# A change to a kernel

A Trainium2 kernel in raw Bass. Each change is traced through the code before it is run; then its result is given, and at the end why.

## The inputs

From the reference program:

~~~python
kernel_name = 'mk_xattn_seq_d4_seqx_r4_80d237'
~~~

The reference program's inputs, by name, type and shape:

~~~text
x: float32 [4, 512, 512]
ctx_2048: float32 [4, 512, 512]
mask_Bx1xSxS2_ff0: float32 [4, 1, 512, 512]
mask_1x1xSxS2_fc1: float32 [1, 1, 512, 512]
mask_Bx1xSxS2_ff1: float32 [4, 1, 512, 512]
L0_xattn_Wq: float32 [512, 512]
L0_xattn_bq: float32 [512]
L0_xattn_Wk: float32 [512, 128]
L0_xattn_bk: float32 [128]
L0_xattn_Wv: float32 [512, 128]
L0_xattn_bv: float32 [128]
L0_xattn_Wo: float32 [512, 512]
L0_xattn_bo: float32 [512]
L0_xattn_gamma: float32 [512]
L0_xattn_beta: float32 [512]
L1_xattn_ln1_s: float32 [512]
L1_xattn_ln1_b: float32 [512]
L1_xattn_w_qkv: float32 [512, 1536]
L1_xattn_b_qkv: float32 [1536]
L1_xattn_w_ao: float32 [512, 512]
L1_xattn_b_ao: float32 [512]
L1_xattn_ln2_s: float32 [512]
L1_xattn_ln2_b: float32 [512]
L1_xattn_w_q: float32 [512, 512]
L1_xattn_b_q: float32 [512]
L1_xattn_w_kv: float32 [512, 1024]
L1_xattn_b_kv: float32 [1024]
L1_xattn_w_co: float32 [512, 512]
L1_xattn_b_co: float32 [512]
L1_xattn_ln3_s: float32 [512]
L1_xattn_ln3_b: float32 [512]
L1_xattn_w1: float32 [512, 2048]
L1_xattn_b1: float32 [2048]
L1_xattn_w2: float32 [2048, 512]
L1_xattn_b2: float32 [512]
L2_xattn_ln1_w: float32 [512]
L2_xattn_ln1_b: float32 [512]
L2_xattn_ln2_w: float32 [512]
L2_xattn_ln2_b: float32 [512]
L2_xattn_maa_x: float32 [512]
L2_xattn_maa_w1: float32 [512, 160]
L2_xattn_maa_w2: float32 [5, 32, 512]
L2_xattn_maa_stack: float32 [1, 5, 512]
L2_xattn_time_decay: float32 [512]
L2_xattn_td_w1: float32 [512, 64]
L2_xattn_td_w2: float32 [64, 512]
L2_xattn_u: float32 [32, 16, 1]
L2_xattn_Wr: float32 [512, 512]
L2_xattn_Wk: float32 [512, 512]
L2_xattn_Wv: float32 [512, 512]
L2_xattn_Wg: float32 [512, 512]
L2_xattn_Wo: float32 [512, 512]
L2_xattn_gn_w: float32 [512]
L2_xattn_gn_b: float32 [512]
L2_xattn_ffn_maa_k: float32 [512]
L2_xattn_ffn_maa_r: float32 [512]
L2_xattn_Wfk: float32 [512, 512]
L2_xattn_Wfr: float32 [512, 512]
L2_xattn_Wfv: float32 [512, 512]
L3_xattn_ln1_w: float32 [512]
L3_xattn_ln1_b: float32 [512]
L3_xattn_ln2_w: float32 [512]
L3_xattn_ln2_b: float32 [512]
L3_xattn_maa_x: float32 [512]
L3_xattn_maa_w1: float32 [512, 160]
L3_xattn_maa_w2: float32 [5, 32, 512]
L3_xattn_maa_stack: float32 [5, 512]
L3_xattn_time_decay: float32 [512]
L3_xattn_decay_w1: float32 [512, 64]
L3_xattn_decay_w2: float32 [64, 512]
L3_xattn_faaaa: float32 [32, 16]
L3_xattn_Wr: float32 [512, 512]
L3_xattn_Wk: float32 [512, 512]
L3_xattn_Wv: float32 [512, 512]
L3_xattn_Wg: float32 [512, 512]
L3_xattn_Wo: float32 [512, 512]
L3_xattn_gn_w: float32 [512]
L3_xattn_gn_b: float32 [512]
L3_xattn_ffn_maa_k: float32 [512]
L3_xattn_ffn_maa_r: float32 [512]
L3_xattn_ffn_Wk: float32 [512, 512]
L3_xattn_ffn_Wr: float32 [512, 512]
L3_xattn_ffn_Wv: float32 [512, 512]
~~~

## The kernel

This version passes the check below. Parts that the changes do not touch are left out, as marked.

~~~python
from contextlib import ExitStack
import concourse.bass as bass
from concourse import mybir
F32 = mybir.dt.float32
F32R = mybir.dt.float32r
ALU = mybir.AluOpType
ACT = mybir.ActivationFunctionType
AX = mybir.AxisListType
P = 128
B, L, H = 4, 512, 512
C = H // P
FFN = 4
WSLOTS = 3
RING = 3
RING0 = 4
OBANK = 7
LAG = 2
PSLOTS = LAG + 1
# ... lines 19 to 31 left out
SMALL_MAA, SMALL_TD1, SMALL_TD2 = 0, C * 160, C * 224
HEADS = 8
HS = 16
BLOCK = 8
NB = L // BLOCK
# ... lines 37 to 39 left out
    def reach(self, *label):
        self.count += 1
        assert label not in self.marks, label
        self.marks[label] = self.count
        return self.sem, 1
    def when(self, *label):
        return self.sem, (self.known[label] if self.known is not None else 1)
# ... lines 47 to 49 left out
    def take(self, *label):
        self.labels.append(label)
        n = len(self.labels) - 1
        return RING0 + n % RING, self.labels[n - RING] if n >= RING else None
    def bank(self, *label):
        return RING0 + (self.known[label] if self.known is not None else 0) % RING
SIGNALS = ['tile_ready', 'scores_ready', 'context_ready', 'mlp_ready', 'fresh_ready',
           'act_emptied', 'dve_emptied', 'exp_done', 'act_done', 'scores_taken', 'dve_done', 'inverse_done',
           'pool_done', 'normalised']
LOADS = ['x_in', 'xT_in', 'ctx_in', 'rows_in', 'mask0_in', 'mask1_in', 'mask2_in', 's0_in', 'mixers_in', 'stack0', 'stack1', 'x_stored']
def build(nc, a, known, samples=B):
    base = -(-nc.sbuf_base // 32) * 32
    top = nc.sbuf_usable_end
    def place(name, shape, offset, dt=F32):
        n = 1
        for s in shape[1:]:
            n *= s
        assert base + offset + 4 * n <= top, (name, offset + 4 * n)
        return nc.alloc_sbuf_tensor_at(name, shape, dt, offset=base + offset), offset + -(-4 * n // 32) * 32
    at = 0
    x, at = place('x', [P, C, H], at)
    ctxT, at = place('ctxT', [P, C, L], at)
    wring, at = place('wring', [P, WSLOTS, C * H], at)
    maskA, at = place('maskA', [P, C, L], at)
    maskB, at = place('maskB', [P, C, L], at)
    neg, at = place('neg', [P, C, L], at)
    khi0, _ = place('khi0', [P, L], at - 4 * C * L, F32R)
    klo0, _ = place('klo0', [P, L], at - 4 * (C - 1) * L, F32R)
    cols, at = place('cols', [P, C * len(VECTORS)], at)
    scaled, at = place('scaled', [P, 3 * C], at)
    ident, at = place('ident', [P, P], at)
    head_sum, at = place('head_sum', [P, P], at)
    centre, at = place('centre', [P, P], at)
    masks, at = place('masks', [P, 16], at)
    stats, at = place('stats', [P, C, 6], at)
    moments, at = place('moments', [P, C, 2], at)
    rstd, at = place('rstd', [P, C], at)
    varep, at = place('varep', [P, C], at)
    minus_half, at = place('minus_half', [P, 32], at)
    top_common = at
    rows, at = place('rows', [P, NROWS, H], at)
    srcT, at = place('srcT', [P, C, L], at)
    v1, at = place('v1', [P, C, H], at)
    v0, _ = place('v0', [P, C, 8, 32], at - 8192)
    oT, at = place('oT', [P, C, L], at)
    probs, at = place('probs', [P, PSLOTS, C, L], at)
    xn, _ = place('xn', [P, C, H], at - 4 * PSLOTS * C * L)
    pT, at = place('pT', [P, 4, C, L], at)
    hidden, _ = place('hidden', [P, C, L], at - 4 * (4 + PSLOTS - 1) * C * L)
    hidden_hi, _ = place('hidden_hi', [P, 2, C, L], at - 4 * 4 * C * L, F32R)
    hidden_lo, _ = place('hidden_lo', [P, 2, C, L], at - 4 * 2 * C * L, F32R)
    mlp_w, _ = place('mlp_w', [P, 2, 2, C * H], at, F32R)
    qstack, at = place('qstack', [96, 2, 4, L], at, F32R)
    kstack, at = place('kstack', [96, 2, 4, L], at, F32R)
    split, at = place('split', [P, 2, L], at)
    hi, at = place('hi', [P, 4, L], at, F32R)
    lo, at = place('lo', [P, 4, L], at, F32R)
    row_max, at = place('row_max', [P, PSLOTS, C], at)
    row_sum, at = place('row_sum', [P, PSLOTS, C], at)
    row_inv, at = place('row_inv', [P, PSLOTS, C], at)
    at = top_common
    xa, at = place('xa', [P, C, L + 1], at)
    sx, at = place('sx', [P, C, L], at)
    mix, at = place('mix', [P, 4, C, L], at)
    xn2, _ = place('xn2', [P, C, H], at - 16 * C * L)
    low_z = at
    ffn_w, at = place('ffn_w', [P, 2, 2, C * H], at, F32R)
    low_act = at
    act_hi, at = place('act_hi', [P, 3, C, L], at, F32R)
    act_lo, _ = place('act_lo', [P, 4, C, L], low_z - 16 * C * L, F32R)
    zstack, over = place('zstack', [96, 5, L], low_z, F32R)
    tdh, over = place('tdh', [64, L], over)
    decay, over = place('decay', [P, C, L], low_z + 8 * C * H)
# ... lines 123 to 145 stand in the diff
    rk1, at = place('rk1', [P, L // 2], at)
# ... lines 147 to 153 stand in the diff
    rk2, over = place('rk2', [P, 2, L // 4, 2], over)
    rk0, over = place('rk0', [P, L], over)
    yn, _ = place('yn', [P, C, L], top_common)
    low_sx = top_common + 4 * C * (L + 1)
    low_sx = -(-low_sx // 32) * 32
    entry, over = place('entry', [P, NB, HS], low_sx)
    y_tok, over = place('y_tok', [P, C, P], over)
    recT, _ = place('recT', [P, C, L], low_z - 16 * C * L)
    with ExitStack() as stack:
        ps = stack.enter_context(nc.psum_tensor('ps', [P, 8, 512], F32))
        sems = {n: stack.enter_context(nc.semaphore(n)) for n in SIGNALS + LOADS + [f'w{i}' for i in range(WSLOTS)]}
        setup_in = stack.enter_context(nc.semaphore('setup_in'))
        sig = {n: Signal(sems[n], (known or {}).get(n)) for n in SIGNALS}
        ring = Ring((known or {}).get('ring'))
        S = sig
        tile_ready, act_emptied, dve_emptied = S['tile_ready'], S['act_emptied'], S['dve_emptied']
        act_done, dve_done, pool_done = S['act_done'], S['dve_done'], S['pool_done']
        def col(name, c):
            return cols[:, COL[name] + c:COL[name] + c + 1]
# ... lines 173 to 194 left out
        def take(pe, *label):
            bank, before = ring.take(*label)
            if before is not None:
                evac_wait(pe, before)
            return ps[:, bank, :]
        uses = {b: n for n, b in enumerate(BLOCKS)}
        def weights(name):
            return wring[:, uses[name] % WSLOTS, :]
# ... lines 203 to 206 left out
        def load_weights(sp, upto, freed):
            while loaded[0] <= uses[upto]:
                n = loaded[0]
                sp.wait_ge(*freed(BLOCKS[n - WSLOTS]))
                sp.dma_start(wring[:, n % WSLOTS, :], a['blocks'][n]).then_inc(sems[f'w{n % WSLOTS}'], 16)
                loaded[0] += 1
        LAST = {'kv0': ('v', 0, 3), 'q0': ('q', 0, 3), 'o0': ('out', 0, 3),
                'v1': ('v', 1, 3), 'q1': ('q', 1, 3), 'k1': ('k', 1, 3), 'o1': ('out', 1, 3),
                'v2': ('v', 2, 3), 'q2': ('q', 2, 3), 'k2': ('k', 2, 3), 'o2': ('out', 2, 3)}
        for i in range(FFN):
            LAST[f'up_{i}'] = ('up', i, 3)
        for l in (2, 3):
            LAST |= {f'small_{l}': ('decay', l, 3), f'k_{l}': ('kp', l, 3),
                     f'r_{l}': ('rp', l, 3), f'v_{l}': ('vp', l, 3), f'g_{l}': ('gp', l, 3), f'o_{l}': ('wo', l, 3),
                     f'fk_{l}': ('fk', l, 3), f'fr_{l}': ('fr', l, 3), f'fv_{l}': ('fv', l, 3)}
        MLP_ORDER = [n for n in BLOCKS if n.startswith(('up', 'down'))]
        SPLIT = {n: (mlp_w, k) for k, n in enumerate(MLP_ORDER)}
        for l in (2, 3):
            SPLIT |= {f'{n}_{l}': (ffn_w, k) for k, n in enumerate(('o', 'fk', 'fr', 'fv'))}
        def used(name):
# ... lines 227 to 234 stand in the diff
        def act_w(act, name, *first):
            buf, k = SPLIT[name]
            w_wait(act, name)
            if k >= 2:
                order = MLP_ORDER if buf is mlp_w else [f'{n}_{name[-1]}' for n in ('o', 'fk', 'fr', 'fv')]
                act.wait_ge(*used(order[k - 2]))
            for w in first:
                act.wait_ge(*w)
            nc.scalar.activation(w_parts(name)[0], weights(name), ACT.Copy).then_inc(*act_done.reach('whi', name))
        def pool_w(pool, name):
            pool.wait_ge(*act_done.when('whi', name))
            high, low = w_parts(name)
# ... lines 247 to 253 stand in the diff
            for fc in range(C):
                if ready is not None:
                    ready(fc)
                for k, (w, x_) in enumerate(three(w_parts(name), src)):
                    m = nc.tensor.matmul(tile, w[:, fc * H + oc * P:fc * H + (oc + 1) * P], x_[:, fc, :],
                                         start=(fc == 0 and k == 0), stop=(fc == C - 1 and k == 2))
            m.then_inc(*fin)
        def to_N3(pe, tile, name, src, tc, fin=None, ready=None, begins=True, ends=True):
# ... lines 262 to 270 left out
        def to_T(pe, tile, w, src, oc, base_=0, fin=None, fcs=range(C), ready=None):
# ... lines 272 to 278 left out
        def to_N(pe, tile, w, src, tc, n=H, base_=0, fin=None, ready=None):
# ... lines 280 to 293 left out
        def dve_norm(dve, tag, out, before, after=None):
# ... lines 295 to 302 left out
        def pool_norm(pool, tag, eps, tiles=range(C)):
# ... lines 304 to 310 left out
        def pe_turn(pe, tag, src, what, wait, matrix=None):
# ... lines 312 to 325 left out
                act.wait_ge(*tile_ready.when('lnT', tag, c))
# ... lines 327 to 354 left out
        def pe_q(pe, A, g, fcs=range(C), tile=None, ready=None):
# ... lines 356 to 358 left out
        def pe_k(pe, A, g, fcs=range(C), tile=None, ready=None):
# ... lines 360 to 364 left out
        def pe_values(pe, A, tiles=range(C)):
# ... lines 366 to 453 left out
        def sp_stack(sp, A, g, kinds='qk'):
# ... lines 455 to 660 left out
        MIX_ROW = {'k': 0, 'w': 1, 'v': 2, 'r': 3, 'g': 4}
        MIX_AT = {'w': 3, 'k': 0, 'v': 1, 'r': 2, 'g': 3}
        HI_AT = {'xk2': 0, 'xr2': 1, 'gated': 2, 'kk': 2}
        def mix_wait(eng, l, name, c):
            eng.wait_ge(*(dve_done if c == C - 1 and name != 'g' else pool_done).when('mix', l, name, c))
        def pe_rwkv(pe, l):
# ... lines 667 to 720 stand in the diff
                    w_wait(pe, f'g_{l}')
                to_T(pe, take(pe, 'gp', l, c), weights(f'g_{l}'), mix[:, MIX_AT['g']], c, fin=tile_ready.reach('gp', l, c),
                     ready=(lambda fc: mix_wait(pe, l, 'g', fc)) if c == 0 else None)
            def values_to_tokens(hg):
                pe.wait_ge(*act_emptied.when('vp', l, hg))
# ... lines 726 to 783 left out
                tile = take(pe, 'yt', l, hg) if half == 0 else tile
# ... lines 785 to 797 left out
                m.then_inc(*(tile_ready.reach('yt', l, hg) if half == 1 else S['context_ready'].reach('yt0', l, hg)))
# ... lines 799 to 805 left out
            def variance(hg):
                pe.wait_ge(*act_done.when('sqT', l, hg))
                tile = take(pe, 'var', l, hg)
                for tc in range(C):
                    m = nc.tensor.matmul(tile[:, tc * HEADS:(tc + 1) * HEADS], sqT[:, tc * P:(tc + 1) * P],
                                         masks[:, 4:4 + HEADS], start=True, stop=True)
                m.then_inc(*tile_ready.reach('var', l, hg))
            def roots_to_features(hg):
                pe.wait_ge(*(dve_done if hg == C - 1 else pool_done).when('rstd_j', l, hg))
                tile = take(pe, 'rs', l, hg)
                for tc in range(C):
# ... lines 817 to 828 stand in the diff
                    if fc == C - 1:
                        m.then_inc(*tile_ready.reach('wo', l, tc))
            def middle(hg, n):
                if hg + 1 < C:
                    project(hg + 1, 'krv'[n])
                else:
                    gate(n)
            for hg in range(C):
# ... lines 837 to 872 stand in the diff
                      ready=(lambda fc: pe.wait_ge(*dve_done.when('xr2_lo', l, fc))) if tc == 0 else None)
            parts_wait(pe, f'fv_{l}')
            for tc in range(C):
                to_N3(pe, take(pe, 'fv', l, tc), f'fv_{l}', (act_hi[:, 2], act_lo[:, 3]), tc, tile_ready.reach('fv', l, tc),
                      ready=(lambda fc: pe.wait_ge(*dve_done.when('kk_lo', l, fc))) if tc == 0 else None)
        def dve_rwkv(dve, l):
            def shift_mix(tag, mixes, then=None):
# ... lines 880 to 888 left out
                for k, (at_, name, out_label) in enumerate(mixes):
                    for c in range(C + 1):
                        if c < C:
                            if k == 0:
                                shift(c)
                                if c % 2 == 0:
                                    dve.wait_ge(*dve_done.when('sx', tag, c))
                            nc.vector.scalar_tensor_tensor(mix[:, at_, c, :], sx[:, c, :], col(f'{name}_{l}', c),
                                                           xa[:, c, 1:L + 1], ALU.mult, ALU.add)\
# ... lines 898 to 904 stand in the diff
                dve.wait_ge(*dve_done.when('s0_sum'))
                nc.vector.tensor_scalar(smean[:, :], smean[:, :], 1.0 / HS, None, ALU.mult).then_inc(*dve_done.reach('s0_mean'))
                dve.wait_ge(*dve_done.when('s0_mean'))
                nc.vector.tensor_tensor(s0c[:, :, :], s0[:, :, :], smean[:, :].unsqueeze(2).to_broadcast([P, C, HS]),
                                        ALU.subtract).then_inc(*dve_done.reach('s0c'))
# ... lines 910 to 940 stand in the diff
                nc.vector.tensor_tensor(out, in0, in1, ALU.mult).then_inc(*dve_done.reach(*label))
            def pair_products(hg):
                s = hg % 2
                k, r = kT[:, s, :], rT[:, s, :]
                dve.wait_ge(*act_emptied.when('kp', l, hg))
# ... lines 946 to 980 left out
                    dve.wait_ge(*tile_ready.when('yt', l, hg - 1))
# ... lines 982 to 1048 left out
            def normalise(hg):
                dve.wait_ge(*tile_ready.when('rs', l, hg))
                nc.vector.scalar_tensor_tensor(yn[:, hg, :], yT[:, :], col(f'gn_w_{l}', hg), ps[:, ring.bank('rs', l, hg), :],
                                               ALU.mult, ALU.mult).then_inc(*dve_emptied.reach('rs', l, hg))
            def gated(c):
                dve.wait_ge(*act_emptied.when('gp', l, c))
# ... lines 1055 to 1060 stand in the diff
                for level in range(3):
# ... lines 1062 to 1067 stand in the diff
                if hg > 0:
# ... lines 1069 to 1082 stand in the diff
            variance_out(C - 1)
            inverse_root(C - 1)
# ... lines 1085 to 1090 stand in the diff
                dve.wait_ge(*dve_done.when('wo', l, tc))
            dve_norm(dve, f'f{l}', xn2, add_wo)
# ... lines 1093 to 1098 stand in the diff
                nc.vector.tensor_tensor(recT[:, tc, :], ps[:, ring.bank('fv', l, tc), :], gT[:, tc, :], ALU.mult)\
                    .then_inc(*dve_emptied.reach('fv', l, tc))
                dve.wait_ge(*dve_emptied.when('fv', l, tc))
# ... lines 1102 to 1104 left out
            if l == 2:
                dve_norm(dve, 'a3', xn2, add_ffn)
# ... lines 1107 to 1149 stand in the diff
                    .then_inc(*act_emptied.reach('gp', l, c))
            def middle(hg, n):
                if hg + 1 < C:
                    heads_in(hg + 1, 'krv'[n])
                else:
                    gate_in(n)
            def y_tokens(hg):
                act.wait_ge(*tile_ready.when('yt', l, hg))
# ... lines 1158 to 1174 left out
            def spread(hg, half):
# ... lines 1176 to 1179 left out
                for h in range(HEADS // 2):
                    ins = nc.scalar.activation(state_bd[:, :, HS * h:HS * (h + 1)],
                                               entry[:, NB // 2 * half:NB // 2 * (half + 1), :], ACT.Identity,
                                               scale=masks[:, 4 + h:5 + h])
                ins.then_inc(*act_done.reach('state_bd', l, hg, half))
            for hg in range(C):
# ... lines 1186 to 1188 left out
                act.wait_ge(*dve_done.when('r4', l, hg))
                if hg == 0:
# ... lines 1191 to 1218 stand in the diff
            high_part('gated', C - 1, 2, dve_done.when('gated', l, C - 1))
            act_norm(act, f'f{l}', xa, f'ln2_w_{l}', f'ln2_b_{l}', shift=1)
# ... lines 1221 to 1236 stand in the diff
                    .then_inc(*act_emptied.reach('fr', l, tc))
        def pool_rwkv(pool, l):
            def previous(tag, token):
                nc.gpsimd.tensor_copy(xa[:, :, 0:1], ctxT[:, :, token:token + 1]).then_inc(*pool_done.reach('prev', tag))
                pool.wait_ge(*pool_done.when('prev', tag))
                for c in (1, 3):
# ... lines 1243 to 1263 stand in the diff
                    two = in_[:, hg, :].rearrange('p (b two) -> p b two', two=2)
                    nc.gpsimd.tensor_tensor(out[:, hg, :], two[:, :, 0], two[:, :, 1], ALU.mult)\
                        .then_inc(*pool_done.reach(label, l, hg))
                    pool.wait_ge(*pool_done.when(label, l, hg))
            def first_entry(hg):
                if hg == 0:
                    pool.wait_ge(*dve_done.when('s0c'))
                    pool.wait_ge(*dve_emptied.when('mix', l, 'g', C - 1))
                else:
                    pool.wait_ge(*act_done.when('state_bd', l, hg - 1, 1))
                    pool.wait_ge(*dve_done.when('state_bd', l, hg - 1, 1))
                nc.gpsimd.tensor_copy(entry[:, 0, :], s0c[:, hg, :]).then_inc(*pool_done.reach('entry0', l, hg))
            def inverse_root(hg):
                pool.wait_ge(*dve_emptied.when('var', l, hg))
                nc.gpsimd.tensor_tensor(hinv[:, :, :], hvar[:, :, :], minus_half[:, :].rearrange('p (a b) -> p a b', b=HEADS),
                                        ALU.pow).then_inc(*pool_done.reach('inverse_root', l, hg))
                pool.wait_ge(*pool_done.when('inverse_root', l, hg))
                if hg > 0:
# ... lines 1282 to 1297 stand in the diff
            pool_w(pool, f'fv_{l}')
        AHEAD = ['ctx_in', 'mask0_in', 'xT_in'] + [f'w{n}' for n in range(WSLOTS)]
        def ahead(sp, name, index, clear=True):
            if clear:
                sp.sem_clear(sems[name])
# ... lines 1303 to 1314 left out
        with nc.Fori(0, samples) as b:
# ... lines 1316 to 1321 left out
            with nc.Block() as block:
# ... lines 1323 to 1356 left out
                def _(act):
# ... lines 1358 to 1369 left out
                    for k, name in enumerate(MLP_ORDER):
                        if name.startswith('up'):
                            i = int(name[-1])
                            for c in range(C):
# ... lines 1374 to 1376 left out
                                nc.scalar.activation(hidden[:, c, :], ps[:, ring.bank('up', i, c), :],
                                                     ACT.Gelu_apprx_tanh, bias=col(f'b1_{i}', c))\
                                    .then_inc(*act_emptied.reach('up', i, c))
                                act.wait_ge(*act_emptied.when('up', i, c))
                                if i >= 2:
                                    act.wait_ge(*S['mlp_ready'].when(f'down_{i - 2}'))
                                nc.scalar.activation(hidden_hi[:, i % 2, c, :], hidden[:, c, :], ACT.Copy)\
# ... lines 1384 to 1389 stand in the diff
                def _(dve):
                    dve_attention(dve, A0)
# ... lines 1392 to 1422 left out
                def _(pool):
# ... lines 1424 to 1446 left out
                    pool_w(pool, 'up_0')
                    pool_norm(pool, 'ln3', 1e-5)
                    pool.wait_ge(sems['rows_in'], 48)
                    pool_w(pool, 'up_1')
# ... lines 1451 to 1456 stand in the diff
                def _(sp):
                    def load(dst, src, name):
                        sp.dma_start(dst, src).then_inc(sems[name], 16)
                    load(rows[:, 0:4, :], a['rows0'].unsqueeze(0).to_broadcast([P, 4, H]), 'rows_in')
                    sp.wait_ge(sems['x_stored'], 16)
# ... lines 1462 to 1483 left out
                    sp_stack(sp, A2, 1, 'q')
                    sp_stack(sp, A2, 2)
# ... lines 1486 to 1497 stand in the diff
                    ahead(sp, 'mask0_in', b + 1)
                    sp.wait_ge(*dve_done.when('xr2', 3, C - 1))
                    ahead(sp, 'xT_in', b + 1)
                    for n in (1, 2, 0):
                        sp.wait_ge(*freed(BLOCKS[len(BLOCKS) - WSLOTS + (n - len(BLOCKS)) % WSLOTS]))
                        ahead(sp, f'w{n}', b + 1)
                    fin = dve_done.when('x', 3, C - 1)
# ... lines 1505 to 1535 left out
    k2, w2 = np.split(g('w_kv'), 2, 1)
# ... lines 1537 to 1546 left out
    mixers = []
    for l in (2, 3):
        g = lambda n: v[f'L{l}_xattn_' + n]
        td, u = ('td', 'u') if l == 2 else ('decay', 'faaaa')
        wf = {c: g(f'Wf{c}') if l == 2 else g(f'ffn_W{c}') for c in 'krv'}
        small = _block(g('maa_w1'))
# ... lines 1553 to 1586 left out
    for _ in range(2):
# ... lines 1588 to 1593 left out
~~~

## The check

Each version is built for the chip and then run in the instruction-level simulator with its race detector on. The run must end, and the outputs must be finite and agree with the reference within bounds. A version can fail by a data race, a semaphore race, a deadlock, NaN or inf, wrong values, a read of memory that it has not written, or a refusal by the build. The simulator fills memory that was never written with NaN and refuses most reads of bytes that still belong to an earlier tile.

## Change 1, to the kernel above

~~~diff
--- before.py
+++ after.py
@@ -123,23 +123,20 @@
     kT, over = place('kT', [P, 2, L], over)
     rT, over = place('rT', [P, 2, L], over)
     assert over <= low_act
-    mixers, over = place('mixers', [96, 5 * H], low_act)
-    mix_w, over = place('mix_w', [96, 5 * H], over, F32R)
-    z, over = place('z', [32, 2, L], over)
-    assert over <= at
+    z, over = place('z', [32, 2, L], low_act)
     state_bd, over = place('state_bd', [P, NB // 2, P], low_act)
     other, _ = place('other', [P, 4, 256], low_act)
     fresh, _ = place('fresh', [P, NB, HS], low_act + 4 * NB * HS)
     assert over <= low_act + 8 * C * L
+    mixers3, _ = place('mixers3', [96, 5 * H], at)
     w2, at = place('w2', [P, C, L // 2], at)
     w4, at = place('w4', [P, C, L // 4], at)
     w8, at = place('w8', [P, C, L // 8], at)
     vT, at = place('vT', [P, 2, L], at)
+    mix_w3, over = place('mix_w3', [96, 5 * H], at, F32R)
     v_blocks, at = place('v_blocks', [P, C, 4, 2, 4, HS], at)
     k_tok, at = place('k_tok', [P, C, P], at)
-    yT, at = place('yT', [P, L], at)
-    sqT, at = place('sqT', [P, L], at)
-    rstd_j, at = place('rstd_j', [P, C, HEADS, HS], at)
+    assert over <= at
     hvar, at = place('hvar', [P, C, HEADS], at)
     hroot, at = place('hroot', [P, C, HEADS], at)
     hinv, at = place('hinv', [P, C, HEADS], at)
@@ -147,7 +144,14 @@
     s0, at = place('s0', [P, C, HS], at)
     s0c, at = place('s0c', [P, C, HS], at)
     smean, at = place('smean', [P, C], at)
+    mixers2, _ = place('mixers2', [96, 5 * H], low_z - 12 * C * L)
+    mix_w2, over = place('mix_w2', [96, 5 * H], at, F32R)
+    yT, at = place('yT', [P, L], at)
+    sqT, at = place('sqT', [P, L], at)
+    rstd_j, at = place('rstd_j', [P, C, HEADS, HS], at)
     gT, at = place('gT', [P, C, L], at)
+    assert over <= at
+    MIXERS, MIX_W = {2: mixers2, 3: mixers3}, {2: mix_w2, 3: mix_w3}
     low_mask = 4 * (2 * C * H + WSLOTS * C * H)
     r_blocks, _ = place('r_blocks', [P, 4 * 520], low_mask)
     rk4, over = place('rk4', [P, 4, L // 8, 4], low_mask + 8 * C * L)
@@ -227,8 +231,10 @@
             if name.startswith('down'):
                 return S['mlp_ready'].when(name)
             return tile_ready.when(*LAST[name])
+        def low_made(name):
+            return (dve_done if name[:2] in ('o_', 'fk') else pool_done).when('wlo', name)
         def freed(name):
-            return pool_done.when('wlo', name) if name in SPLIT else used(name)
+            return low_made(name) if name in SPLIT else used(name)
         def w_parts(name):
             buf, k = SPLIT[name]
             return buf[:, k % 2, 0, :], buf[:, k % 2, 1, :]
@@ -247,7 +253,11 @@
             nc.gpsimd.tensor_tensor(low, weights(name), high.bitcast(F32), ALU.subtract).then_inc(*pool_done.reach('wlo', name))
         def parts_wait(pe, name):
             pe.wait_ge(*act_done.when('whi', name))
-            pe.wait_ge(*pool_done.when('wlo', name))
+            pe.wait_ge(*low_made(name))
+        def dve_w(dve, name):
+            dve.wait_ge(*act_done.when('whi', name))
+            high, low = w_parts(name)
+            nc.vector.tensor_tensor(low, weights(name), high.bitcast(F32), ALU.subtract).then_inc(*dve_done.reach('wlo', name))
         def three(w, src):
             return ((w[0], src[0]), (w[1], src[0]), (w[0], src[1]))
         def to_T3(pe, tile, name, src, oc, fin, ready=None):
@@ -667,54 +677,64 @@
             pe_norm_turn(pe, f'a{l}', xn2)
             w_wait(pe, f'small_{l}')
             small = weights(f'small_{l}')
-            for part, (n0, rows_) in enumerate(((0, 128), (128, 32))):
-                tile = ps[:, part, :]
-                for fc in range(C):
-                    if part == 0:
-                        pe.wait_ge(*dve_done.when('xin', l, fc))
-                    m = nc.tensor.matmul(tile[0:rows_, :], small[:, SMALL_MAA + fc * 160 + n0:SMALL_MAA + fc * 160 + n0 + rows_],
-                                         mix[:, 2, fc, :], start=(fc == 0), stop=(fc == C - 1))
-                m.then_inc(*tile_ready.reach('z', l, part))
-            pe.wait_ge(*pool_done.when('mix_w', l))
+            FIRST = {'k': 3, 'r': OBANK, 'v': 2}
+            def mixer(part, fc):
+                n0, rows_ = ((0, 128), (128, 32))[part]
+                pe.wait_ge(*dve_done.when('xin', l, fc))
+                m = nc.tensor.matmul(ps[0:rows_, part, :], small[:, SMALL_MAA + fc * 160 + n0:SMALL_MAA + fc * 160 + n0 + rows_],
+                                     mix[:, 1, fc, :], start=(fc == 0), stop=(fc == C - 1))
+                if fc == C - 1:
+                    m.then_inc(*tile_ready.reach('z', l, part))
+            def decay_in(fc, mixed):
+                src = mix[:, MIX_AT['w'], fc, :] if mixed else xa[:, fc, 1:L + 1]
+                if mixed:
+                    pe.wait_ge(*dve_emptied.when('mix', l, 'w', fc))
+                m = nc.tensor.matmul(ps[0:64, 2, :], small[:, SMALL_TD1 + fc * 64:SMALL_TD1 + (fc + 1) * 64], src,
+                                     start=(fc == 0 and not mixed), stop=(fc == C - 1 and mixed))
+                if fc == C - 1 and mixed:
+                    m.then_inc(*tile_ready.reach('td', l))
             def mixing(name, c):
                 f = MIX_ROW[name]
                 if c == 0:
                     pe.wait_ge(*dve_done.when('z_lo', l, name))
-                    pe.wait_ge(*(act_emptied.when('z', l, int(f == 4)) if name in 'rg' else act_done.when('z_hi2', l, name)))
+                    pe.wait_ge(*(act_emptied.when('z', l, int(f == 4)) if name in 'vg' else act_done.when('z_hi2', l, name)))
                 tile = take(pe, 'mix', l, name, c)
-                nc.tensor.matmul(tile, mix_w[0:96, f * H + c * P:f * H + (c + 1) * P], zstack[0:96, f, :],
+                nc.tensor.matmul(tile, MIX_W[l][0:96, f * H + c * P:f * H + (c + 1) * P], zstack[0:96, f, :],
                                  start=True, stop=True).then_inc(*tile_ready.reach('mix', l, name, c))
-            def project(hg, name, fcs=range(C), tile=None):
-                if hg == 0:
+            def project(hg, name, fcs=range(C)):
+                if hg == 0 and 0 in fcs:
                     w_wait(pe, f'{name}_{l}')
-                tile = take(pe, f'{name}p', l, hg) if tile is None else tile
+                tile = take(pe, f'{name}p', l, hg) if hg > 0 else ps[:, FIRST[name], :]
                 to_T(pe, tile, weights(f'{name}_{l}'), mix[:, MIX_AT[name]], hg, fcs=fcs,
                      fin=tile_ready.reach(f'{name}p', l, hg) if C - 1 in fcs else None,
                      ready=(lambda fc: mix_wait(pe, l, name, fc)) if hg == 0 else None)
-                return tile
-            for name in 'kw':
-                for c in range(C):
-                    mixing(name, c)
-            project(0, 'k')
+            for fc in range(C):
+                mixer(0, fc)
+            decay_in(0, False)
+            decay_in(1, False)
+            pe.wait_ge(*(pool_done if l == 2 else dve_done).when('mix_w', l))
+            for c in range(3):
+                mixing('w', c)
+            decay_in(2, False)
+            mixing('w', 3)
+            decay_in(3, False)
+            for c in range(C):
+                mixing('k', c)
+                decay_in(c, True)
+            for c in range(C):
+                mixing('r', c)
+                mixer(1, c)
             for c in range(C):
                 mixing('v', c)
-            tile = take(pe, 'td', l)
-            for fc in range(C):
-                mix_wait(pe, l, 'w', fc)
-                m = nc.tensor.matmul(tile[0:64, :], small[:, SMALL_TD1 + fc * 64:SMALL_TD1 + (fc + 1) * 64],
-                                     mix[:, MIX_AT['w'], fc, :], start=(fc == 0), stop=(fc == C - 1))
-            m.then_inc(*tile_ready.reach('td', l))
-            for c in range(C):
-                mixing('r', c)
+                project(0, 'k', (c,))
             pe.wait_ge(*act_emptied.when('td', l))
             for c in range(C):
-                tile = take(pe, 'decay', l, c)
-                nc.tensor.matmul(tile, small[0:64, SMALL_TD2 + c * P:SMALL_TD2 + (c + 1) * P], tdh[:, :],
+                nc.tensor.matmul(take(pe, 'decay', l, c), small[0:64, SMALL_TD2 + c * P:SMALL_TD2 + (c + 1) * P], tdh[:, :],
                                  start=True, stop=True).then_inc(*tile_ready.reach('decay', l, c))
-            project(0, 'v')
-            project(0, 'r')
             for c in range(C):
                 mixing('g', c)
+                project(0, 'r', (c,))
+            project(0, 'v')
             y_bank = ps[:, OBANK, :]
             def gate(c):
                 if c == 0:
@@ -817,12 +837,12 @@
                     m = nc.tensor.transpose(tile[:, tc * P:(tc + 1) * P],
                                             rstd_j[:, tc, :, :].rearrange('p h j -> p (h j)'), ident[:, :])
                 m.then_inc(*tile_ready.reach('rs', l, hg))
-            def wo(fc):
-                if fc == 0:
+            def wo(fc, tiles=range(C)):
+                if fc == 0 and 0 in tiles:
                     parts_wait(pe, f'o_{l}')
                     pe.wait_ge(*dve_done.when('fresh', l, C - 1))
                 pe.wait_ge(*dve_done.when('gated_lo', l, fc))
-                for tc in range(C):
+                for tc in tiles:
                     for k, (w, x_) in enumerate(three(w_parts(f'o_{l}'), (act_hi[:, 2], act_lo[:, 2]))):
                         m = nc.tensor.matmul(ps[:, tc, :], x_[:, fc, tc * P:(tc + 1) * P], w[:, fc * H:(fc + 1) * H],
                                              start=(fc == 0 and k == 0), stop=(fc == C - 1 and k == 2), skip_group_check=True)
@@ -837,36 +857,43 @@
                 values_to_tokens(hg)
                 pair_sums(hg, 0)
                 pair_sums(hg, 1)
+                middle(hg, 0)
                 if hg > 0:
                     tokens_to_y(hg - 1)
                 pair_sums(hg, 2)
                 keys_to_tokens(hg)
-                middle(hg, 0)
                 if hg > 0:
                     variance(hg - 1)
                 fresh_state(hg)
                 pair_sums4(hg)
                 bonus_low(hg)
                 middle(hg, 1)
+                if hg == C - 1:
+                    gate(C - 1)
                 if hg > 0:
                     roots_to_features(hg - 1)
                 bonus_high(hg)
                 tile = from_state(hg, 0, None)
                 middle(hg, 2)
                 from_state(hg, 1, tile)
-            wo(0)
+            wo(0, (0, 1))
             tokens_to_y(C - 1)
+            wo(0, (2, 3))
+            variance(C - 1)
             wo(1)
-            variance(C - 1)
-            gate(C - 1)
             roots_to_features(C - 1)
             wo(2)
             wo(3)
             pe_norm_turn(pe, f'f{l}', xn2)
             parts_wait(pe, f'fk_{l}')
-            for c in range(C):
-                to_T3(pe, take(pe, 'fk', l, c), f'fk_{l}', (act_hi[:, 0], act_lo[:, 1]), c, tile_ready.reach('fk', l, c),
-                      ready=(lambda fc: pe.wait_ge(*dve_done.when('xk2_lo', l, fc))) if c == 0 else None)
+            for fc in range(C):
+                pe.wait_ge(*dve_done.when('xk2_lo', l, fc))
+                for c in range(C):
+                    for k, (w, x_) in enumerate(three(w_parts(f'fk_{l}'), (act_hi[:, 0], act_lo[:, 1]))):
+                        m = nc.tensor.matmul(ps[:, c, :], w[:, fc * H + c * P:fc * H + (c + 1) * P], x_[:, fc, :],
+                                             start=(fc == 0 and k == 0), stop=(fc == C - 1 and k == 2), skip_group_check=True)
+                    if fc == C - 1:
+                        m.then_inc(*tile_ready.reach('fk', l, c))
             parts_wait(pe, f'fr_{l}')
             for tc in range(C):
                 to_N3(pe, take(pe, 'fr', l, tc), f'fr_{l}', (act_hi[:, 1], act_lo[:, 2]), tc, tile_ready.reach('fr', l, tc),
@@ -898,7 +925,7 @@
                                 .then_inc(*dve_done.reach(out_label, l, c))
                         if c > 0 and then is not None:
                             then(out_label, c - 1, at_)
-            shift_mix(f'a{l}', ((2, 'maa_x', 'xin'),))
+            shift_mix(f'a{l}', ((1, 'maa_x', 'xin'),))
             if l == 2:
                 dve.wait_ge(sems['s0_in'], 16)
                 nc.vector.tensor_reduce(smean[:, :], s0[:, :, :], AX.X, ALU.add).then_inc(*dve_done.reach('s0_sum'))
@@ -910,31 +937,31 @@
             def mixed(name, chunks=range(C)):
                 for c in chunks:
                     dve.wait_ge(*tile_ready.when('mix', l, name, c))
-                    if name == 'r':
+                    if name == 'v':
                         dve.wait_ge(*tile_ready.when('z', l, 1))
                     if name == 'g':
                         dve.wait_ge(*tile_ready.when('td', l))
                     nc.vector.scalar_tensor_tensor(mix[:, MIX_AT[name], c, :], ps[:, ring.bank('mix', l, name, c), :],
                                                    col(f'maa_{name}_{l}', c), sx[:, c, :], ALU.add, ALU.mult)\
                         .then_inc(*dve_emptied.reach('mix', l, name, c))
-                    if c == C - 1 and name != 'g':
+                    if c == C - 1 and name not in 'gw':
                         dve.wait_ge(*dve_emptied.when('mix', l, name, c))
                         m = mix[:, MIX_AT[name], c, :]
                         nc.vector.tensor_tensor(m, m, xa[:, c, 1:L + 1], ALU.add).then_inc(*dve_done.reach('mix', l, name, c))
             def z_low(name):
                 dve.wait_ge(*act_done.when('z_hi', l, name))
-                nc.vector.tensor_tensor(zstack[32:64, MIX_ROW[name], :], z[:, 'kwvrg'.index(name) % 2, :],
+                nc.vector.tensor_tensor(zstack[32:64, MIX_ROW[name], :], z[:, 'wkrvg'.index(name) % 2, :],
                                         zstack[0:32, MIX_ROW[name], :].bitcast(F32), ALU.subtract)\
                     .then_inc(*dve_done.reach('z_lo', l, name))
+            z_low('w')
             z_low('k')
-            z_low('w')
+            mixed('w')
+            z_low('r')
             mixed('k')
             z_low('v')
-            mixed('w')
-            z_low('r')
+            mixed('r')
+            mixed('v')
             z_low('g')
-            for name in 'vr':
-                mixed(name)
             def tokens(ap, t):
                 return ap.rearrange('p (b two t) -> p b two t', two=2, t=t)
             def times(out, in0, in1, *label):
@@ -1055,6 +1082,11 @@
                 dve.wait_ge(*dve_emptied.when('rs', l, c))
                 nc.vector.scalar_tensor_tensor(mix[:, 2, c, :], yn[:, c, :], col(f'gn_b_{l}', c), gT[:, c, :], ALU.add, ALU.mult)\
                     .then_inc(*dve_done.reach('gated', l, c))
+            def low_part(name, c, place_):
+                dve.wait_ge(*act_done.when(name + '_hi', l, c))
+                nc.vector.tensor_tensor(act_lo[:, place_, c, :], mix[:, place_, c, :],
+                                        act_hi[:, HI_AT[name], c, :].bitcast(F32), ALU.subtract)\
+                    .then_inc(*dve_done.reach(name + '_lo', l, c))
             mixed('g')
             for hg in range(C):
                 pair_products(hg)
@@ -1062,6 +1094,8 @@
                     bonus(hg, level)
                 if hg > 0:
                     variance_out(hg - 1)
+                if hg == C - 1:
+                    dve_w(dve, f'o_{l}')
                 bonus(hg, 4)
                 states(hg)
                 spread(hg, 0)
@@ -1069,14 +1103,9 @@
                     normalise(hg - 1)
                 if hg == C - 1:
                     gated(0)
+                    low_part('gated', 0, 2)
+                    gated(1)
                 spread(hg, 1)
-            def low_part(name, c, place_):
-                dve.wait_ge(*act_done.when(name + '_hi', l, c))
-                nc.vector.tensor_tensor(act_lo[:, place_, c, :], mix[:, place_, c, :],
-                                        act_hi[:, HI_AT[name], c, :].bitcast(F32), ALU.subtract)\
-                    .then_inc(*dve_done.reach(name + '_lo', l, c))
-            low_part('gated', 0, 2)
-            gated(1)
             gated(2)
             low_part('gated', 1, 2)
             low_part('gated', 2, 2)
@@ -1085,6 +1114,7 @@
             normalise(C - 1)
             gated(C - 1)
             low_part('gated', C - 1, 2)
+            dve_w(dve, f'fk_{l}')
             def add_wo(tc):
                 dve.wait_ge(*tile_ready.when('wo', l, tc))
                 nc.vector.tensor_tensor(x[:, tc, :], ps[:, tc, :], x[:, tc, :], ALU.add).then_inc(*dve_done.reach('wo', l, tc))
@@ -1093,6 +1123,10 @@
             shift_mix(f'f{l}', ((1, 'ffn_k', 'xk2'), (2, 'ffn_r', 'xr2')), low_part)
             for c in range(C):
                 low_part('kk', c, 3)
+            if l == 2:
+                dve.wait_ge(*act_done.when('mix_w', 3))
+                nc.vector.tensor_tensor(mix_w3[64:96, :], mixers3[64:96, :], mix_w3[64:96, :].bitcast(F32), ALU.subtract)\
+                    .then_inc(*dve_done.reach('mix_w', 3))
             def add_ffn(tc):
                 dve.wait_ge(*act_emptied.when('fr', l, tc))
                 dve.wait_ge(*tile_ready.when('fv', l, tc))
@@ -1107,43 +1141,51 @@
             else:
                 for tc in range(C):
                     add_ffn(tc)
+        def act_mixers(act, l):
+            act.wait_ge(sems['mixers_in'], 16 * (l - 1))
+            nc.scalar.activation(MIX_W[l][:, :], MIXERS[l][:, :], ACT.Copy).then_inc(*act_done.reach('mix_w', l))
         def act_rwkv(act, l):
             act_norm(act, f'a{l}', xa, f'ln1_w_{l}', f'ln1_b_{l}', shift=1)
-            act.wait_ge(sems['mixers_in'], 16 * (l - 1))
-            nc.scalar.activation(mix_w[:, :], mixers[:, :], ACT.Copy).then_inc(*act_done.reach('mix_w', l))
-            for k, name in enumerate('kwvrg'):
-                f = MIX_ROW[name]
+            def mixer_in(name):
+                k, f = 'wkrvg'.index(name), MIX_ROW[name]
                 part, row = (0, 32 * f) if f < 4 else (1, 0)
                 act.wait_ge(*tile_ready.when('z', l, part))
                 src = ps[row:row + 32, part, :]
                 if k >= 2:
-                    act.wait_ge(*dve_done.when('z_lo', l, 'kwvrg'[k - 2]))
+                    act.wait_ge(*dve_done.when('z_lo', l, 'wkrvg'[k - 2]))
                 nc.scalar.activation(z[:, k % 2, :], src, ACT.Tanh).then_inc(*act_done.reach('z', l, name))
                 nc.scalar.activation(zstack[0:32, f, :], src, ACT.Tanh).then_inc(*act_done.reach('z_hi', l, name))
-                fin = act_emptied.reach('z', l, part) if name in 'rg' else act_done.reach('z_hi2', l, name)
+                fin = act_emptied.reach('z', l, part) if name in 'vg' else act_done.reach('z_hi2', l, name)
                 nc.scalar.activation(zstack[64:96, f, :], src, ACT.Tanh).then_inc(*fin)
+            FIRST = {'k': 3, 'r': OBANK, 'v': 2}
             def heads_in(hg, names=('k', 'v', 'r')):
                 for name in names:
                     out = {'k': kT, 'v': vT, 'r': rT}[name]
                     act.wait_ge(*tile_ready.when(f'{name}p', l, hg))
-                    nc.scalar.activation(out[:, hg % 2, :], ps[:, ring.bank(f'{name}p', l, hg), :], ACT.Copy)\
+                    bank = FIRST[name] if hg == 0 else ring.bank(f'{name}p', l, hg)
+                    nc.scalar.activation(out[:, hg % 2, :], ps[:, bank, :], ACT.Copy)\
                         .then_inc(*act_emptied.reach(f'{name}p', l, hg))
             def high_part(name, c, place_, ready):
                 act.wait_ge(*ready)
                 nc.scalar.activation(act_hi[:, HI_AT[name], c, :], mix[:, place_, c, :], ACT.Copy)\
                     .then_inc(*act_done.reach(name + '_hi', l, c))
+            for name in 'wkrv':
+                mixer_in(name)
+            act.wait_ge(*tile_ready.when('td', l))
+            nc.scalar.activation(tdh[:, :], ps[0:64, 2, :], ACT.Tanh).then_inc(*act_emptied.reach('td', l))
+            mixer_in('g')
             heads_in(0, 'k')
-            act.wait_ge(*tile_ready.when('td', l))
-            nc.scalar.activation(tdh[:, :], ps[0:64, ring.bank('td', l), :], ACT.Tanh).then_inc(*act_emptied.reach('td', l))
-            for c in range(C):
-                act.wait_ge(*tile_ready.when('decay', l, c))
-                nc.scalar.activation(decay[:, c, :], ps[:, ring.bank('decay', l, c), :], ACT.Exp, bias=col(f'decay_{l}', c))\
-                    .then_inc(*act_emptied.reach('decay', l, c))
+            for c in range(C + 1):
+                if c < C:
+                    act.wait_ge(*tile_ready.when('decay', l, c))
+                    nc.scalar.activation(decay[:, c, :], ps[:, ring.bank('decay', l, c), :], ACT.Exp, bias=col(f'decay_{l}', c))\
+                        .then_inc(*act_emptied.reach('decay', l, c))
+                if c > 0:
+                    act.wait_ge(*act_emptied.when('decay', l, c - 1))
+                    nc.scalar.activation(decay[:, c - 1, :], decay[:, c - 1, :], ACT.Exp, scale=-1.0)\
+                        .then_inc(*act_done.reach('w', l, c - 1))
+            heads_in(0, 'r')
             heads_in(0, 'v')
-            for c in range(C):
-                act.wait_ge(*act_emptied.when('decay', l, c))
-                nc.scalar.activation(decay[:, c, :], decay[:, c, :], ACT.Exp, scale=-1.0).then_inc(*act_done.reach('w', l, c))
-            heads_in(0, 'r')
             def gate_in(c):
                 act.wait_ge(*tile_ready.when('gp', l, c))
                 nc.scalar.activation(gT[:, c, :], ps[:, ring.bank('gp', l, c), :], ACT.Silu)\
@@ -1191,28 +1233,29 @@
                     act.wait_ge(*pool_done.when('r_clear'))
                 nc.scalar.activation(in_blocks(0), rT[:, hg % 2, :].rearrange('p (g b t) -> p b g t', b=4, t=8)[:, :, :, 0:4],
                                      ACT.Copy).then_inc(*act_done.reach('r_left', l, hg))
+                if hg == C - 1:
+                    act_w(act, f'o_{l}')
+                middle(hg, 0)
                 if hg > 0:
                     y_out(hg - 1)
                 act.wait_ge(*tile_ready.when('kt', l, hg))
                 nc.scalar.activation(k_tok[:, :, :], ps[:, ring.bank('kt', l, hg), :], ACT.Copy)\
                     .then_inc(*act_emptied.reach('kt', l, hg))
-                middle(hg, 0)
                 act.wait_ge(*S['fresh_ready'].when(l, hg))
                 nc.scalar.activation(other[:, :, :], ps[:, 0:4, 256:512], ACT.Identity,
                                      scale=masks[:, 13:14]).then_inc(*act_done.reach('other', l, hg))
                 middle(hg, 1)
                 if hg == C - 1:
-                    act_w(act, f'o_{l}')
+                    gate_in(C - 1)
                 spread(hg, 0)
                 if hg == C - 1:
                     high_part('gated', 0, 2, dve_done.when('gated', l, 0))
                 spread(hg, 1)
                 middle(hg, 2)
+            high_part('gated', 1, 2, dve_done.when('gated', l, 1))
             y_tokens(C - 1)
-            high_part('gated', 1, 2, dve_done.when('gated', l, 1))
             y_out(C - 1)
             high_part('gated', 2, 2, dve_done.when('gated', l, 2))
-            gate_in(C - 1)
             act.wait_ge(*dve_emptied.when('var', l, C - 1))
             nc.scalar.activation(hroot[:, :, :], hvar[:, :, :], ACT.Sqrt).then_inc(*act_done.reach('root', l, C - 1))
             act_w(act, f'fk_{l}', dve_done.when('r_right', l, C - 1), tile_ready.when('kt', l, C - 1))
@@ -1221,16 +1264,17 @@
             for c in range(C):
                 high_part('xk2', c, 1, dve_done.when('xk2', l, c))
             act_w(act, f'fr_{l}')
+            if l == 2:
+                act_mixers(act, 3)
             for c in range(C):
                 high_part('xr2', c, 2, dve_done.when('xr2', l, c))
+            act_w(act, f'fv_{l}')
             for c in range(C):
                 act.wait_ge(*tile_ready.when('fk', l, c))
-                nc.scalar.activation(mix[:, 3, c, :], ps[:, ring.bank('fk', l, c), :], ACT.Relu)\
-                    .then_inc(*act_emptied.reach('fk', l, c))
+                nc.scalar.activation(mix[:, 3, c, :], ps[:, c, :], ACT.Relu).then_inc(*act_emptied.reach('fk', l, c))
                 act.wait_ge(*act_emptied.when('fk', l, c))
                 nc.scalar.activation(mix[:, 3, c, :], mix[:, 3, c, :], ACT.Square).then_inc(*act_done.reach('kk', l, c))
                 high_part('kk', c, 3, act_done.when('kk', l, c))
-            act_w(act, f'fv_{l}')
             for tc in range(C):
                 act.wait_ge(*tile_ready.when('fr', l, tc))
                 nc.scalar.activation(gT[:, tc, :], ps[:, ring.bank('fr', l, tc), :], ACT.Sigmoid)\
@@ -1243,21 +1287,17 @@
                     pool.wait_ge(*act_emptied.when('lnT', tag, c))
                     nc.gpsimd.tensor_tensor(sx[:, c, :], xa[:, c, 0:L], xa[:, c, 1:L + 1], ALU.subtract)\
                         .then_inc(*pool_done.reach('sx', tag, c))
+            if l == 2:
+                nc.gpsimd.memset(r_blocks[:, 0:4 * L], 0.0).then_inc(*pool_done.reach('r_clear'))
             pool_norm(pool, f'a{l}', 1e-5)
             previous(f'a{l}', 1)
-            pool.wait_ge(*pool_done.when('sx', f'a{l}', 3))
-            pool.wait_ge(*act_done.when('mix_w', l))
-            nc.gpsimd.tensor_tensor(mix_w[64:96, :], mixers[64:96, :], mix_w[64:96, :].bitcast(F32), ALU.subtract)\
-                .then_inc(*pool_done.reach('mix_w', l))
             def add_xa(name, c):
                 pool.wait_ge(*dve_emptied.when('mix', l, name, c))
                 m = mix[:, MIX_AT[name], c, :]
                 nc.gpsimd.tensor_tensor(m, m, xa[:, c, 1:L + 1], ALU.add).then_inc(*pool_done.reach('mix', l, name, c))
-            for name in 'kwvr':
+            for name in 'krv':
                 for c in range(C - 1):
                     add_xa(name, c)
-            if l == 2:
-                nc.gpsimd.memset(r_blocks[:, 0:4 * L], 0.0).then_inc(*pool_done.reach('r_clear'))
             def decays(hg):
                 pool.wait_ge(*act_done.when('w', l, hg))
                 for out, in_, label in ((w2, decay, 'w2'), (w4, w2, 'w4'), (w8, w4, 'w8')):
@@ -1282,16 +1322,16 @@
                     pool.wait_ge(*tile_ready.when('rs', l, hg - 1))
                 nc.gpsimd.tensor_copy(rstd_j[:, :, :, :], hinv[:, :, :].unsqueeze(3).to_broadcast([P, C, HEADS, HS]))\
                     .then_inc(*pool_done.reach('rstd_j', l, hg))
-            for hg in range(C):
-                decays(hg)
+            decays(0)
+            first_entry(0)
+            pool.wait_ge(*dve_done.when('r_right', l, 0))
             for c in range(C):
                 add_xa('g', c)
-            for hg in range(C):
+            for hg in range(1, C):
+                decays(hg)
+            for hg in range(1, C):
                 first_entry(hg)
-                if hg > 0:
-                    inverse_root(hg - 1)
-            pool_w(pool, f'o_{l}')
-            pool_w(pool, f'fk_{l}')
+                inverse_root(hg - 1)
             pool_norm(pool, f'f{l}', 1e-5)
             previous(f'f{l}', 0)
             pool_w(pool, f'fr_{l}')
@@ -1384,6 +1424,7 @@
                                     .then_inc(*act_done.reach('hidden_hi', i, c))
                         if k + 2 < len(MLP_ORDER):
                             act_w(act, MLP_ORDER[k + 2])
+                    act_mixers(act, 2)
                     for l in (2, 3):
                         act_rwkv(act, l)
                 @block.vector
@@ -1451,6 +1492,11 @@
                     pool_bias(pool, 'mlp', 0, lambda e, tc: e.wait_ge(*dve_done.when('xn', 'ln3', tc)))
                     for name in MLP_ORDER[2:]:
                         pool_w(pool, name)
+                    pool.wait_ge(*act_done.when('mix_w', 2))
+                    pool.wait_ge(*pool_done.when('wlo', 'down_3'))
+                    nc.gpsimd.tensor_tensor(mix_w2[64:96, :], mixers2[64:96, :], mix_w2[64:96, :].bitcast(F32), ALU.subtract)\
+                        .then_inc(*pool_done.reach('mix_w', 2))
+                    pool.wait_ge(*pool_done.when('mix_w', 2))
                     for l in (2, 3):
                         pool_rwkv(pool, l)
                 @block.sync
@@ -1486,12 +1532,13 @@
                     load_weights(sp, 'o2', freed)
                     sp_stack(sp, A2, 3)
                     load_weights(sp, 'down_3', freed)
+                    sp.wait_ge(*tile_ready.when('lnT', 'ln3', C - 1))
+                    load(mixers2[:, :], a['mixers'][0], 'mixers_in')
                     sp.wait_ge(*dve_done.when('x', 1, C - 1))
                     load(s0[:, :, :], a['ctx'][b, 2:2 + HS, :].rearrange('(c r) (q j) -> (r q) c j', c=C, j=HS), 's0_in')
-                    load(mixers[:, :], a['mixers'][0], 'mixers_in')
-                    load_weights(sp, 'small_3', freed)
-                    sp.wait_ge(*dve_done.when('x', 2, C - 1))
-                    load(mixers[:, :], a['mixers'][1], 'mixers_in')
+                    load_weights(sp, 'fr_2', freed)
+                    sp.wait_ge(*tile_ready.when('yt', 2, C - 1))
+                    load(mixers3[:, :], a['mixers'][1], 'mixers_in')
                     load_weights(sp, 'fv_3', freed)
                     sp.wait_ge(*pool_done.when('prev', 'f3'))
                     ahead(sp, 'ctx_in', b + 1)
~~~

### Trace

1. Hunks in order.
 - Layout: `mixers`/`mix_w` become `mixers2/3` and `mix_w2/3`; `z` moves to `low_act`; `yT`, `sqT`, `rstd_j` move after `smean`.
 - `low_made`, `dve_w`: low parts of `o_` and `fk` go to the Vector engine, signalled on `dve_done`.
 - PE front: `xin` in `mix[:, 1]`, z in banks 0/1, td in bank 2, first k/r/v in banks 3/7/2; order w, k, r, v, g.
 - PE: `wo` is split by tiles; in the head loop `middle(hg, 0)` moves up and `gate(C - 1)` moves in; fk uses banks 0 to 3.
 - DVE: new mix order, earlier `dve_w`, `low_part`, `gated(1)`, and the `mix_w3` subtraction.
 - ACT: `act_mixers`, `mixer_in`, decay pipelining, earlier `act_w` for o and fv, earlier `gate_in(C - 1)`.
 - Pool: early `r_clear`, `add_xa` for k, r, v, and `decays(1..3)` later.
 - ACT, Pool and SP top level: `act_mixers(act, 2)`, the `mix_w2` subtraction, the loads of `mixers2`, `mixers3`, `fr_2`.

2. Layout. From `low_act`, `act_hi` takes 24576 bytes. `mixers3` (10240) lies over w2 4096, w4 2048, w8 1024 and 3072 bytes of vT. `mix_w3` (10240) lies exactly over v_blocks 8192 + k_tok 2048, so `over <= at` holds with equality. `mix_w2` (10240) lies within yT+sqT+rstd_j+gT = 14336. The same buffers are summed as before, so the final `at` does not grow. No refusal here.

3. Does `xin` in `mix[:, 1]` overwrite `mixers2` too early? `mixers2` starts at `low_z - 24576`, which is `mix[:, 1]`. ACT reads it, Pool waits `act_done.when('mix_w', 2)`, subtracts, then waits `pool_done.when('mix_w', 2)` before `pool_rwkv`. The a2 normalisation goes through `pool_norm` after that, and xa feeds `xin`. The full dve_norm wait is left out, but the chain from `pool_norm` is visible in the order of calls. Nothing is found against it.

4. Are z and td consistent? `mixed('v')` overwrites `mix[:, 1]`, and waits `tile_ready.when('z', l, 1)`, the last mixer(1) read. `mixed('g')` overwrites `mix[:, 3]`, and waits td. td adds the xa product and the unadded w product in bank 2, with start only at fc 0 unmixed and stop only at fc 3 mixed. Skipping `add_xa` for w is therefore arithmetically right. v reuses bank 2 after PE waits `act_emptied.when('td', l)`. The part-0 emptied signal comes from v, the last reader in `'wkrv'`. Closed.

5. Does the new front lock up? ACT runs w, k, r, v, td, g. r needs z_lo w and v needs z_lo k, both ahead in DVE's list; g needs z_lo r, also ahead of `mixed('k')`. PE reaches td after mixing k and the w evacuations. Decay takes ring banks that ACT frees in order; mixing g needs z_lo g, which DVE issues after mixed v, whose tiles PE has already issued. No cycle.

6. Pool now waits `dve_done.when('r_right', l, 0)` before `add_xa('g', c)`. gate alone uses that mix, in hg = 3, and hg = 0 has `decays(0)` and `first_entry(0)` first. yn lies over xa, but normalise(0) needs rstd_j(0), after all `add_xa`. Closed.

7. Low parts: `dve_w(o)` in hg = 3 waits whi from ACT after r_left, without a visible dependence on later DVE work. It writes `low_z + 8192..16384`, the zstack tail and tdh, dead since mixing g and decay. `dve_w(fk)` follows act_w fk, which waits r_right and kt. `low_made` selects `dve_done` for both, in `parts_wait` and in `freed`. Closed.

8. Gate order. `middle(hg, n)` for hg = 3 calls `gate(n)`. The PE sequence in hg = 3 is now: `middle(hg, 0)` gives gate 0; `middle(hg, 1)` gives gate 1; then
 `if hg == C - 1: gate(C - 1)` gives gate 3; then roots_to_features(2), bonus_high, `from_state(hg, 0, None)`; then `middle(hg, 2)` gives gate 2. The order is 0, 1, 3, 2. ACT drains it in the same order, so the ring does not lock.
 What frees the weights of g? `LAST` has `f'g_{l}': ('gp', l, 3)` and the diff leaves it. `g_2` is not in `SPLIT`, so `freed('g_2')` is `used('g_2')`, which is `tile_ready.when('gp', 2, 3)`. Before the change gate 3 came last, after `middle(3, 2)`.
 Each gate reads all of `weights(f'g_{l}')` as its stationary operand through `to_T`, a different column block per c. Gate 2 still reads that wring slot after the count of gate 3.

9. Does anything else hold the overwriting load until gate 2? `load_weights` issues, for the block three after g, `sp.wait_ge(*freed(BLOCKS[n - WSLOTS]))` and then the DMA into `wring[:, n % WSLOTS, :]`. The full BLOCKS list is left out; if it follows the listing in `LAST` (small, k, r, v, g, o, fk, fr, fv), the block is fr. The preceding loads on SP wait for earlier projections such as v, which end in hg = 2. The SP call is `load_weights(sp, 'fr_2', freed)`, and the wait for yt comes only after it. No wait on gp 2 stands ahead of this DMA. tile_ready is a counter: the value for gp 3 is below that for gp 2.
 So the DMA may write the whole 8192-byte row of each partition while PE is still at roots_to_features, bonus_high, from_state or gate 2. The Trainium skill's DMA page says the ordering an author has is semaphores awaited by the issuing engine; here the awaited one fires too early. The conflict is a DMA write to SBUF against a PE read, unordered, in every sample and again in layer 3.

10. Remaining places. fk holds four groups in four separate banks, each starting once, so the PSUM page's rule on two open groups in one bank does not bite. ACT reads bank c after its own final matmul. `wo(0, (0, 1))` then `(2, 3)` keeps starts per bank. `mixers3` loads after yt(3), past the uses of w2..w8 and vT. Moving fv's act_w ahead of the fk drains waits `used('fk')`, which needs no ACT drain. Nothing there fails first.

11. Weighing: the one fault found is the slot of g being freed by gate 3 while gate 2 is still to read it. The missing order exists on every schedule, so a race detector should report it in layer 2, whether or not the values come out wrong. No deadlock or refusal was found that would come earlier. The forecast is a data race on wring.

Verdict before the run: it fails with a data race (chance of passing: 5 in 100).

### Result

The version failed with a data race.

~~~text
RaceCondition: Single-core race (core 0)
READ(wring_51) without proper synchronization with prior op WRITE(wring_51) that updates w2 to 144, but this READ only waited on w2 >= 128. The prior op is SDMA packets on HWDGE queue of SP (qSPDynamicHW) engines 0,1,2,3,4,5,6,7,8,9,10,11,12,13,14,15 (#354 on engine 0).
Prior Instruction I-11868 :  SP DMACopy wait:S[tile_ready]>=411 out=[dt.float32@wring_51_set+4096:[[6144, 128], [1, 2048]]] in=[dt.float32@in_blocks_dram_set+6815744:[[2048, 128], [1, 2048]]] queue=qSPDynamicHW mode=Copy oob_is_err=True cce_op=AluOpType.bypass single_packet=False ant_dge_precooked=True  update:S[w2]+=16
Current Instruction I-4532 :  PE Matmult wait:S[act_emptied]>=278 out=[dt.float32@ps_set+3072:[[4096, 128], [1, 512]]] in=[dt.float32@mix_90_set+6144:[[8192, 128], [1, 512]], dt.float32@wring_51_set+4352:[[6144, 128], [1, 128]]] start_tensor_calc=True stop_tensor_calc=False tile_size=(128, 128) tile_position=(0, 0) 
~~~

## Trying a fix

Steps 8 and 9 found this fault. The `READ` at `wring_51_set+4352` is slot 2's column block 2, with `mix_90_set+6144`: gate 2. SP's write, raising w2 to 144, waited only for `tile_ready` 411, gate 3's count. `LAST` must name `('gp', l, 2)`.

~~~diff
--- before.py
+++ after.py
@@ -222,5 +222,5 @@
         for l in (2, 3):
             LAST |= {f'small_{l}': ('decay', l, 3), f'k_{l}': ('kp', l, 3),
-                     f'r_{l}': ('rp', l, 3), f'v_{l}': ('vp', l, 3), f'g_{l}': ('gp', l, 3), f'o_{l}': ('wo', l, 3),
+                     f'r_{l}': ('rp', l, 3), f'v_{l}': ('vp', l, 3), f'g_{l}': ('gp', l, 2), f'o_{l}': ('wo', l, 3),
                      f'fk_{l}': ('fk', l, 3), f'fr_{l}': ('fr', l, 3), f'fv_{l}': ('fv', l, 3)}
         MLP_ORDER = [n for n in BLOCKS if n.startswith(('up', 'down'))]
~~~

Gate 2 is the last gate issued, so its count covers every read of the `g` weights in both layers, and the new gate order stays. SP waits longer, but gate 2 needs nothing loaded after `fr_2`, and the next wait, for `yt` of head group 3, comes later on PE anyway, so no deadlock is expected. No space or count changes. The remaining risk is a second fault later in layer 2 or in layer 3, where the run had not arrived. Chance of passing: 77 in 100.

The patched version passed the check.

The run confirms the cure: SP's refill now waits for the last gate, and no second fault appeared; the patched version was not run on a chip. For the slot of `g` the wait adds no more order than needed. It gives up only loading `fr_2`, and `fr_3` and `fv_3` in layer 3, between gates 3 and 2. "No space or count changes" is loose about the awaited value, which rises from gate 3's count to gate 2's. The entry serves both layers, and no other printed `LAST` entry needs it.

## Why change 1 failed

The rule comes from the code: a `wring` slot may be refilled only after all its readers are done. For matmuls, which PE finishes in issue order, the count of the last reader, or a later one, shows that. Before the change gate 3 was issued last, so `('gp', l, 3)` in `LAST` protected the slot. A chip can be harmed too: no semaphore orders the refill after gate 2's read, and the Trainium skill's DMA page puts any semaphore wait of a DMA on the issuing sequencer, before dispatch.

The trace in hindsight. Steps 8 and 9 decided it, and their finding holds. Step 8's words that each gate "reads all of" the `g` weights are false: the message's read starts at column block 2 and is 128 columns wide, so a gate reads only the column block of its own `c` in each `fc`. The refill writes the whole slot, so the conflict stands. Step 9 rested on the left-out `BLOCKS` order; the DMA's source offset, 6815744 / (128 * 2048) = block 26, agrees with its `fr_2` if eight MLP blocks stand between those of the attention layers and `small_2`. Its claim that the conflict recurs in layer 3 follows from the code but was not shown by the failing run, which stopped at one pair. Step 3 rested on the left-out wait in the normalisation. The patched version differs only in the `LAST` entry, and the check found nothing in the layout, front order and low parts of steps 2 to 7 and 10; no hunk of these was tested alone.

To carry over. When a change reorders the readers of a buffer that is refilled, such as a weight slot, check that the wait which frees it still covers every reader. The reader with the highest index need not be the last one issued.
